# A change to a kernel

A Trainium2 kernel in raw Bass. Each change is traced through the code before it is run; then its result is given, and at the end why.

## The inputs

From the reference program:

~~~python
kernel_name = 'mk_metaformer_d4_conv_nchw256_r2_1d916c'
~~~

The reference program's inputs, by name, type and shape:

~~~text
x: float32 [8, 128, 32, 32]
L0_conv_w_off: float32 [27, 128, 3, 3]
L0_conv_b_off: float32 [27]
L0_conv_w_conv: float32 [128, 1152]
L0_ffn_gate_w: float32 [128, 8]
L0_ffn_gate_b: float32 [8]
L0_ffn_W1: float32 [8, 128, 256]
L0_ffn_b1: float32 [8, 256]
L0_ffn_W2: float32 [8, 256, 128]
L0_ffn_b2: float32 [8, 128]
L1_conv_weight: float32 [128, 128, 3, 3]
L1_conv_bias: float32 [128]
L1_ffn_W_gat: float32 [128, 16]
L1_ffn_att_src: float32 [4, 4]
L1_ffn_att_dst: float32 [4, 4]
L1_ffn_b_gat: float32 [16]
L1_ffn_ln_gamma: float32 [16]
L1_ffn_ln_beta: float32 [16]
L1_ffn_W1: float32 [4, 128, 256]
L1_ffn_b1: float32 [4, 256]
L1_ffn_W2: float32 [4, 256, 128]
L1_ffn_b2: float32 [4, 128]
L1_ffn_edge_index: int32 [2, 524288]
L2_conv_W_in: float32 [128, 512]
L2_conv_conv_w: float32 [256, 1, 4]
L2_conv_conv_b: float32 [256]
L2_conv_W_x: float32 [256, 40]
L2_conv_W_dt: float32 [8, 256]
L2_conv_b_dt: float32 [256]
L2_conv_A_log: float32 [256, 16]
L2_conv_D: float32 [256]
L2_conv_W_out: float32 [256, 128]
L2_ffn_router_w: float32 [8, 128]
L2_ffn_w1: float32 [8, 128, 128]
L2_ffn_b1: float32 [8, 128]
L2_ffn_w2: float32 [8, 128, 128]
L2_ffn_b2: float32 [8, 128]
L3_conv_W: float32 [128, 128, 3, 3]
L3_ffn_gate_w: float32 [128, 8]
L3_ffn_gate_b: float32 [8]
L3_ffn_w1: float32 [8, 128, 512]
L3_ffn_b1: float32 [8, 512]
L3_ffn_w2: float32 [8, 512, 128]
L3_ffn_b2: float32 [8, 128]
~~~

## The kernel

This version passes the check below. Parts that the changes do not touch are left out, as marked.

~~~python
from contextlib import ExitStack
import numpy as np
import concourse.bass as bass
from concourse import mybir
FP32 = mybir.dt.float32
I32 = mybir.dt.int32
U32 = mybir.dt.uint32
BF16 = mybir.dt.bfloat16
ALU = mybir.AluOpType
ACT = mybir.ActivationFunctionType
AX = mybir.AxisListType
P = 128
IMAGES, SIDE = 8, 32
POS = SIDE * SIDE
# ... lines 15 to 17 left out
TILES = TOKENS // P
# ... lines 19 to 30 left out
class Core:
# ... lines 32 to 48 left out
    def image(self, b):
# ... lines 50 to 74 left out
def layernorm(K, tag, eps, padded):
# ... lines 76 to 80 left out
    def view(i, h):
        if padded:
            return K.image(i)[:, 1 + 16 * h:17 + 16 * h, 1:1 + SIDE]
# ... lines 84 to 141 left out
def conv_taps(pe, K, i, h, out, weights):
    for t in range(TAPS):
        ky, kx = t // 3, t % 3
        rhs = K.image(i)[:, 16 * h + ky:16 * h + ky + 16, kx:kx + SIDE]
# ... lines 146 to 208 left out
def deformable(K, tag):
# ... lines 210 to 220 left out
    with ExitStack() as ctx:
        sb = lambda n, shape: ctx.enter_context(nc.sbuf_tensor(f"{tag}_{n}", shape, FP32))
# ... lines 223 to 232 left out
        with nc.Block() as block:
# ... lines 234 to 240 left out
            def _(pe):
                pe.wait_ge(loaded, 96)
                pe.sem_inc(used, 2)
                with pe.Fori(0, IMAGES) as i:
# ... lines 245 to 247 left out
                    for h in range(2):
                        for t in range(TAPS):
                            rhs = K.image(i)[:, 16 * h + t // 3:16 * h + t // 3 + 16, t % 3:t % 3 + SIDE]
# ... lines 251 to 279 left out
            def _(act):
                act.wait_ge(loaded, 96)
                act.sem_inc(abs_done, 2)
                with act.Fori(0, IMAGES) as i:
                    for k in range(ZN):
                        c, j = k // ZS, k % ZS
                        act.wait_ge(z_made, i * ZN + k + 1)
                        act.copy(z[:, c, j * ZW:(j + 1) * ZW], z_bank[k % 4][:, 0:ZW]).then_inc(z_copied, 1)
# ... lines 288 to 297 left out
            def _(dve):
# ... lines 299 to 304 left out
                with dve.Fori(0, IMAGES) as i:
                    link = Link(dve, chain, i * 2 * STEPS)
                    dve.tensor_copy(img[:, :].rearrange("p (y x) -> p y x", x=SIDE), K.image(i)[:, 1:1 + SIDE, 1:1 + SIDE]).then_inc(img_ready, 1)
# ... lines 308 to 331 left out
def moe(K, tag, E, F, kind, names):
# ... lines 333 to 338 left out
    with ExitStack() as ctx:
        sb = lambda n, shape, dt=FP32: ctx.enter_context(nc.sbuf_tensor(f"{tag}_{n}", shape, dt))
        gT = sb("gT", [E, TOKENS])
        L = sb("L", [P, TILES, E])
        with ExitStack() as inner:
# ... lines 344 to 347 left out
            hotT = sc("hotT", [E, TOKENS]) if kind == "first" else None
            zero = sc("zero", [E, 1]) if kind == "first" else None
# ... lines 350 to 352 left out
            turns = [(L, gT)] + ([(hot1, hotT)] if kind == "first" else [])
            with nc.Block() as block:
# ... lines 355 to 379 left out
                def _(act):
# ... lines 381 to 383 left out
                    for _, dst in turns:
                        for g in range(BLOCKS):
                            act.wait_ge(turned, n + 1)
                            act.copy(dst[:, g * BLK:(g + 1) * BLK], K.bank[1 + n % 2][0:E, :]).then_inc(copied, 1)
                            n += 1
                @block.vector
                def _(dve):
# ... lines 391 to 407 left out
                    else:
# ... lines 409 to 422 left out
                        if kind == "first":
# ... lines 424 to 437 left out
                    if kind == "first":
# ... lines 439 to 453 left out
        with nc.Block() as block:
# ... lines 455 to 463 left out
                with pe.Fori(0, IMAGES) as i:
                    for h in range(2):
                        n = i * 2 + h
                        cols = bass.ds(i * POS + h * BLK, BLK)
                        pe.wait_ge(added, n + 1)
                        for k in range(STEPS + LAG):
                            if k < STEPS:
                                e = k // C
                                if k % C == 0 and e >= 3:
                                    pe.wait_ge(hid_gated, n * STEPS + (e - 2) * C)
                                pe.matmul(h_bank[k % 3][:, :], w1[:, e, (k % C) * P:(k % C + 1) * P], K.pad[:, cols], start=True, stop=True).then_inc(hid_ready, 1)
                                if k % C == 0:
                                    pe.matmul(gate_bank[e % 3][:, :], K.ident[0:E, e:e + 1].broadcast_to([E, P]), gT[:, cols], start=True, stop=True).then_inc(gate_spread, 1)
                            if k >= LAG:
                                j = k - LAG
                                pe.wait_ge(hid_gated, n * STEPS + j + 1)
                                pe.matmul(y_bank[h][:, :], w2[:, j, :], hg[j % 3][:, :], start=(j == 0), stop=False)
                        pe.matmul(y_bank[h][:, :], b2[:, :], gT[:, cols], start=False, stop=True).then_inc(y_ready, 1)
            @block.scalar
            def _(act):
                act.wait_ge(wload, 64)
                with act.Fori(0, IMAGES) as i:
                    for h in range(2):
                        n = i * 2 + h
                        for k in range(STEPS):
                            act.wait_ge(hid_ready, n * STEPS + k + 1)
                            act.activation(hid[k % 3][:, :], h_bank[k % 3][:, :], ACT.Relu if kind == "first" else ACT.Gelu, bias=b1[:, k:k + 1]).then_inc(act_done, 1)
            @block.vector
            def _(dve):
                dve.sem_inc(added, 2)
                with dve.Fori(0, IMAGES) as i:
                    for h in range(2):
                        n = i * 2 + h
                        for k in range(STEPS):
                            e = k // C
                            dve.wait_ge(gate_spread, n * E + e + 1)
                            dve.wait_ge(act_done, n * STEPS + k + 1)
                            dve.tensor_tensor(hg[k % 3][:, :], hid[k % 3][:, :], gate_bank[e % 3][:, :], ALU.mult).then_inc(hid_gated, 1)
                        dve.wait_ge(y_ready, n + 1)
                        blk = K.x[:, bass.ds(i * POS + h * BLK, BLK)]
                        if kind == "first":
                            link = Link(dve, ychain, n * 7, apart=True)
                            y = y_bank[h][:, :]
                            clean, tested, other = [f[:, :] for f in fix]
                            dve.wait_ge(added, n + 2)
                            link(dve.tensor_copy(other, y))
                            link(dve.tensor_tensor(tested, other, other, ALU.is_equal))
                            link(dve.tensor_scalar(other, y, -1e4, 1e4, ALU.max, ALU.min))
                            link(dve.memset(clean, 0.0))
                            link(dve.copy_predicated(clean, tested.bitcast(U32), other))
                            link(dve.tensor_scalar(tested, y, 0.0, 0.0, ALU.mult, ALU.is_equal))
                            link(dve.copy_predicated(clean, tested.bitcast(U32), y))
                            dve.tensor_tensor(blk, blk, clean, ALU.add).then_inc(added, 1)
                            continue
                        if kind == "norm2":
                            link = Link(dve, ychain, n)
                            link(dve.tensor_tensor(blk, blk, K.pad[:, bass.ds(i * POS + h * BLK, BLK)], ALU.add))
                        dve.tensor_tensor(blk, blk, y_bank[h][:, :], ALU.add).then_inc(added, 1)
D_INNER, D_STATE, D_CONV, DT_RANK = 256, 16, 4, 8
HALVES = D_INNER // P
DIRECTIONS = 4
DT_ROWS = 96
def flipped(t, d):
    g = t.rearrange("p (y x) -> p y x", x=SIDE)
    if d == 0:
        return g
    if d == 1:
        return g[:, :, ::-1]
    return g[:, ::-1, :] if d == 2 else g[:, ::-1, ::-1]
def state_space(K, tag):
    nc, a = K.nc, K.a
    sem = lambda name: K.sem(f"{tag}_{name}")
    EXP_AND_LN = "natural_log_exp_and_others"
    STEPS, STATES_AHEAD, RING = HALVES * D_STATE, 2, 4
    loaded, const_ready, chain_v, chain_a = sem("loaded"), sem("const_ready"), sem("chain_vector"), sem("chain_act")
    made, freed = sem("shared_bank_made"), sem("shared_bank_freed")
    xm_ready, first_tap, conv_done, xs_ready = sem("xm_ready"), sem("first_tap"), sem("conv_done"), sem("xs_ready")
    low_ready, coarse_ready, rest_ready, finer_ready, split_done = sem("low_ready"), sem("coarse_ready"), sem("rest_ready"), sem("finer_ready"), sem("split_done")
    log_ready, dt_ready, prepared, sg_ready = sem("log_ready"), sem("dt_ready"), sem("prepared"), sem("sg_ready")
    b_ready, c_spread, decay_ready = sem("b_ready"), sem("c_spread"), sem("decay_ready")
# ... lines 544 to 550 stand in the diff
    for d in range(DIRECTIONS):
        for k in range(STEPS):
            if k % HALVES == 0 and not (d == DIRECTIONS - 1 and k == STEPS - HALVES):
                use[d, k] = len(use)
            for name, at in list(PREP.items()) + (list(PREP_IMAGE.items()) if d == DIRECTIONS - 1 else []):
                if at == k:
                    use[d, name] = len(use)
    use[DIRECTIONS - 1, "out"] = len(use)
    use[DIRECTIONS - 1, STEPS - HALVES] = len(use)
    PER_IMAGE = len(use)
    with ExitStack() as ctx:
        sb = lambda n, shape, dt=FP32: ctx.enter_context(nc.sbuf_tensor(f"{tag}_{n}", shape, dt))
        w_in, w_x, w_dt, w_out = sb("w_in", [P, 2 * D_INNER]), sb("w_x", [P, HALVES, DT_ROWS + DT_RANK]), sb("w_dt", [DT_ROWS + DT_RANK, D_INNER]), sb("w_out", [P, HALVES, P])
        conv_w, conv_b, b_dt, dd = sb("conv_w", [P, HALVES, D_CONV]), sb("conv_b", [P, HALVES]), sb("b_dt", [P, HALVES]), sb("d", [P, HALVES])
        decay_rate = sb("decay_rate", [P, HALVES, D_STATE])
        pick = sb("pick", [3 * 32, 32], BF16)
        xm, xp = sb("xm", [P, HALVES, POS]), sb("xp", [P, D_CONV - 1 + POS])
        xs, dt, dtx = [[sb(f"{n}{j}", [P, HALVES, POS]) for j in range(2)] for n in ("xs", "dt", "dtx")]
        rest, coarse = sb("rest", [DT_ROWS + DT_RANK, POS]), sb("coarse", [3 * 32, POS], BF16)
        parts = [sb(f"parts{j}", [3 * 32, POS], BF16) for j in range(2)]
        decay, b_all = [[sb(f"{n}{j}", [P, POS]) for j in range(2)] for n in ("decay", "b_all")]
        st = [sb(f"state{j}", [P, POS]) for j in range(RING)]
        out = [sb(f"weighted{j}", [P, POS]) for j in range(2)]
        y, sg = sb("y", [P, HALVES, POS]), sb("sg", [P, HALVES, POS])
        bank, c_bank, y_bank = K.pair[0], K.pair[1], K.pair[2:4]
        def both(pe, to, rows, pieces):
            for half in range(2):
                cols = slice(half * BLK, (half + 1) * BLK)
                for n, (w, rhs) in enumerate(pieces):
                    last = pe.matmul(to[rows, cols], w, rhs(half), start=(n == 0), stop=(n == len(pieces) - 1))
            return last
        with nc.Block() as block:
            @block.sync
            def _(sp):
                for to, src in ((w_in[:, :], "L2_conv_W_in"), (w_x[:, :, :], "L2_conv_W_x"), (w_dt[DT_ROWS:DT_ROWS + DT_RANK, :], "L2_conv_W_dt"), (w_out[:, :, :], "L2_conv_W_out"),
                                (conv_w[:, :, :], "L2_conv_conv_w"), (conv_b[:, :], "L2_conv_conv_b"), (b_dt[:, :], "L2_conv_b_dt"), (dd[:, :], "L2_conv_D"), (decay_rate[:, :, :], "L2_conv_A_log")):
                    sp.dma_start(to, a[src]).then_inc(loaded, 16)
            @block.gpsimd
            def _(pool):
                pool.memset(xp[:, 0:D_CONV - 1], 0.0).then_inc(const_ready, 1)
                pool.sem_inc(fed, RING)
                def dt_x(q, j, h):
                    pool.wait_ge(dt_ready, q * HALVES + h + 1)
                    pool.nop(nofuse=True)
                    pool.tensor_tensor(dtx[j][:, h, :], dt[j][:, h, :], xs[j][:, h, :], ALU.mult).then_inc(prepared, 1)
                dt_x(0, 0, 0)
                dt_x(0, 0, 1)
                with pool.Fori(0, IMAGES) as i:
                    for d in range(DIRECTIONS):
                        g, j = i * DIRECTIONS + d, d % 2
                        pool.wait_ge(prepared, (g + 1) * HALVES)
                        for k in range(STEPS):
                            s, h = k // HALVES, k % HALVES
                            pool.wait_ge(b_ready, g * D_STATE + s + 1)
# ... lines 605 to 612 stand in the diff
                pe.wait_ge(const_ready, 5)
                pe.sem_inc(summed, 2)
                def project(which, image, n):
                    pe.wait_ge(freed, n)
                    both(pe, bank, slice(0, P), [(w_in[:, which * P:(which + 1) * P], lambda half: K.pad[:, bass.ds(image * POS + half * BLK, BLK)])]).then_inc(made, 1)
                def rows_of(q, j, n):
                    pe.wait_ge(xs_ready, (q + 1) * HALVES)
                    pe.wait_ge(freed, n)
                    both(pe, bank, slice(0, DT_ROWS + DT_RANK), [(w_x[:, h, :], lambda half, h=h: xs[j][:, h, half * BLK:(half + 1) * BLK]) for h in range(HALVES)]).then_inc(made, 1)
                def dt_of(q, h, n):
                    pe.wait_ge(low_ready, q + 1)
                    pe.wait_ge(freed, n)
                    rows = slice(DT_ROWS, DT_ROWS + DT_RANK)
                    both(pe, bank, slice(0, P), [(w_dt[rows, h * P:(h + 1) * P], lambda half: rest[rows, half * BLK:(half + 1) * BLK])]).then_inc(made, 1)
                def spread(to, j, row):
                    return both(pe, to, slice(0, P), [(pick[:, row:row + 1].broadcast_to([3 * 32, P]), lambda half: parts[j][:, half * BLK:(half + 1) * BLK])])
                def spread_b(q, j, s, n):
                    pe.wait_ge(split_done, q + 1)
                    pe.wait_ge(freed, n)
                    spread(bank, j, s).then_inc(made, 1)
                project(0, 0, ahead["xm0"])
                project(1, 0, ahead["xm1"])
                rows_of(0, 0, ahead["dbl"])
                dt_of(0, 0, ahead["dt0"])
                dt_of(0, 1, ahead["dt1"])
                spread_b(0, 0, 0, ahead["b0"])
                spread_b(0, 0, 1, ahead["b1"])
                with pe.Fori(0, IMAGES) as i:
                    for d in range(DIRECTIONS):
                        g, j, base = i * DIRECTIONS + d, d % 2, i * PER_IMAGE + AHEAD
                        for k in range(STEPS + 1):
                            pe.wait_ge(weighted, g * STEPS + k + RING)
                            if k < STEPS and k % HALVES == 0:
                                spread(c_bank, j, D_STATE + k // HALVES).then_inc(c_spread, 1)
                            if k >= 1:
                                s, h = (k - 1) // HALVES, (k - 1) % HALVES
                                if s == 0:
                                    pe.wait_ge(y_out, g * HALVES + h + 1)
                                for half in range(2):
                                    cols = slice(half * BLK, (half + 1) * BLK)
                                    last = pe.matmul(y_bank[h][:, cols], K.ident[:, :], out[(k - 1) % 2][:, cols], start=(s == 0), stop=(s == D_STATE - 1))
                                last.then_inc(summed, 1)
                            if (d, k) in use and not (d == DIRECTIONS - 1 and k == STEPS - HALVES):
                                s = k // HALVES + STATES_AHEAD
# ... lines 657 to 663 stand in the diff
                            if k == PREP["dt0"]:
                                dt_of(g + 1, 0, base + use[d, "dt0"])
                            if k == PREP["dt1"]:
                                dt_of(g + 1, 1, base + use[d, "dt1"])
                    pe.wait_ge(y_gated, i + 2)
                    last_d = DIRECTIONS - 1
                    pe.wait_ge(freed, base + use[last_d, "out"])
                    both(pe, bank, slice(0, P), [(w_out[:, h, :], lambda half, h=h: y[:, h, half * BLK:(half + 1) * BLK]) for h in range(HALVES)]).then_inc(made, 1)
                    spread_b(i * DIRECTIONS + DIRECTIONS, 0, 1, base + use[last_d, STEPS - HALVES])
            @block.scalar
            def _(act):
                act.wait_ge(loaded, 16 * 9)
                act.activation(decay_rate[:, :, :], decay_rate[:, :, :], ACT.Exp).then_inc(chain_a, 1)
                act.wait_ge(chain_a, 1)
                act.mul(decay_rate[:, :, :], decay_rate[:, :, :], -1.0).then_inc(chain_a, 1)
                act.wait_ge(chain_a, 2)
                act.wait_ge(const_ready, 5)
                PER_SEQ = 2 + 3 * HALVES
                at = lambda q, n: q * PER_SEQ + 2 + n
                def link(ins, n):
                    ins.then_inc(chain_a, 1)
                    act.wait_ge(chain_a, n)
                def take_xm(h, image, n):
                    act.wait_ge(made, n + 1)
# ... lines 688 to 697 stand in the diff
                    for h in range(HALVES):
                        act.wait_ge(conv_done, q * HALVES + h + 1)
                        act.activation(xs[j][:, h, :], xs[j][:, h, :], ACT.Silu, bias=conv_b[:, h:h + 1]).then_inc(xs_ready, 1)
                    act.preload_act_table_set(EXP_AND_LN)
                def take_rows(q, j, n, first=False):
                    act.wait_ge(made, n + 1)
                    if not first:
                        act.wait_ge(split_done, q)
# ... lines 706 to 715 stand in the diff
                    act.wait_ge(made, n + 1)
# ... lines 717 to 722 stand in the diff
                def take_b(q, s, n):
                    act.wait_ge(made, n + 1)
                    act.wait_ge(fed, q * STEPS + s * HALVES + 2)
                    act.copy(b_all[s % 2][:, :], bank[:, :]).then_inc(b_ready, 1)
                    act.wait_ge(b_ready, q * D_STATE + s + 1)
# ... lines 728 to 740 stand in the diff
                        g, j, base = i * DIRECTIONS + d, d % 2, i * PER_IMAGE + AHEAD
                        act.wait_ge(dt_ready, (g + 1) * HALVES)
                        for k in range(STEPS):
                            s, h = k // HALVES, k % HALVES
                            act.wait_ge(scanned, g * STEPS + k + 1)
                            act.activation(decay[k % 2][:, :], dt[j][:, h, :], ACT.Exp, scale=decay_rate[:, h, s:s + 1]).then_inc(decay_ready, 1)
                            if h == 0:
                                if k >= HALVES:
                                    n = base + use[d, k - HALVES]
                                else:
                                    n = base + use[d - 1, STEPS - HALVES] if d else base - 1
                                q = (s + 1) // D_STATE
                                take_b(g + q, (s + 1) % D_STATE, n)
                            if d == DIRECTIONS - 1 and k - 2 in (PREP_IMAGE["gate0"], PREP_IMAGE["gate1"]):
                                hh = (k - 2 - PREP_IMAGE["gate0"]) // 2
                                act.wait_ge(made, base + use[d, f"gate{hh}"] + 1)
                                act.wait_ge(y_gated, i + 1)
                                act.activation(sg[:, hh, :], bank[:, :], ACT.Silu).then_inc(sg_ready, 1)
                                act.preload_act_table_set(EXP_AND_LN)
                                act.wait_ge(sg_ready, i * HALVES + hh + 1)
                                act.sem_inc(freed, 1)
# ... lines 762 to 770 stand in the diff
                            if k == PREP["dbl"] + 4:
                                split_rest(g + 1, 1 - j)
# ... lines 773 to 778 stand in the diff
                for m in range(3):
                    dve.tensor_copy(pick[32 * m:32 * m + 32, :], K.ident[32 * m:32 * m + 32, 32 * m:32 * m + 32]).then_inc(const_ready, 1)
                dve.memset(K.pad[:, TOKENS:TOKENS + POS], 0.0).then_inc(const_ready, 1)
                dve.sem_inc(scanned, 2)
                dve.sem_inc(weighted, RING)
                dve.sem_inc(y_out, 2)
                dve.sem_inc(y_gated, 1)
                dve.wait_ge(loaded, 16 * 9)
                dve.wait_ge(const_ready, 5)
                def conv(q, j, h):
                    m = q * HALVES + h
                    dve.wait_ge(first_tap, m + 1)
                    link = Link(dve, chain_v, m * (TAPS_LEFT - 1))
                    for t in range(1, D_CONV):
                        ins = dve.scalar_tensor_tensor(xs[j][:, h, :], xp[:, t:t + POS], conv_w[:, h, t:t + 1], xs[j][:, h, :], ALU.mult, ALU.add)
                        if t < D_CONV - 1:
                            link(ins)
                    ins.then_inc(conv_done, 1)
                def leave_rest(q):
                    dve.wait_ge(coarse_ready, q + 1)
                    dve.tensor_tensor(rest[0:96, :], rest[0:96, :], coarse[:, :], ALU.subtract).then_inc(rest_ready, 1)
                def last_part(q, j):
                    dve.wait_ge(finer_ready, q + 1)
                    dve.tensor_tensor(parts[j][64:96, :], rest[64:96, :], coarse[64:96, :], ALU.subtract).then_inc(split_done, 1)
                def dt_half(q, j, h):
                    dve.wait_ge(log_ready, q * HALVES + h + 1)
                    dve.tensor_tensor(dt[j][:, h, :], dt[j][:, h, :], dtx[j][:, h, :], ALU.add).then_inc(dt_ready, 1)
                def take_y(i, d, h):
                    g, j = i * DIRECTIONS + d, d % 2
                    dve.wait_ge(summed, g * STEPS + STEPS - HALVES + h + 1 + 2)
                    to = flipped(y[:, h, :], d)
                    grid = lambda t: t.rearrange("p (y x) -> p y x", x=SIDE)
                    if d == 0:
                        dve.scalar_tensor_tensor(to, grid(xs[j][:, h, :]), dd[:, h:h + 1], grid(y_bank[h][:, :]), ALU.mult, ALU.add).then_inc(y_out, 1)
                    else:
                        dve.scalar_tensor_tensor(xs[j][:, h, :], xs[j][:, h, :], dd[:, h:h + 1], y_bank[h][:, :], ALU.mult, ALU.add).then_inc(added, 1)
                        dve.wait_ge(added, i * (HALVES * (DIRECTIONS - 1)) + (d - 1) * HALVES + h + 1)
                        dve.tensor_tensor(to, to, grid(xs[j][:, h, :]), ALU.add).then_inc(y_out, 1)
                conv(0, 0, 0)
                conv(0, 0, 1)
                leave_rest(0)
                last_part(0, 0)
                dt_half(0, 0, 0)
                dt_half(0, 0, 1)
                with dve.Fori(0, IMAGES) as i:
                    for d in range(DIRECTIONS):
                        g, j = i * DIRECTIONS + d, d % 2
                        for k in range(STEPS + 1):
                            if k < STEPS:
                                dve.wait_ge(decay_ready, g * STEPS + k + 1)
                                dve.wait_ge(fed, g * STEPS + k + 1 + RING)
                                dve.tensor_tensor_scan(st[k % RING][:, :], decay[k % 2][:, :], st[k % RING][:, :], 0.0, ALU.mult, ALU.add).then_inc(scanned, 1)
                            if d > 0 and k in (1, 2):
                                take_y(i, d - 1, k - 1)
                            if k >= 1:
                                s = (k - 1) // HALVES
                                dve.wait_ge(c_spread, g * D_STATE + s + 1)
# ... lines 836 to 849 stand in the diff
                    dve.wait_ge(y_out, (i + 1) * DIRECTIONS * HALVES + 2)
                    dve.tensor_tensor(y[:, :, :], y[:, :, :], sg[:, :, :], ALU.mult).then_inc(y_gated, 1)
                    dve.wait_ge(made, i * PER_IMAGE + AHEAD + use[DIRECTIONS - 1, "out"] + 1)
                    blk = K.x[:, bass.ds(i * POS, POS)]
                    dve.scalar_tensor_tensor(blk, bank[:, :], 1.0 / DIRECTIONS, blk, ALU.mult, ALU.add).then_inc(freed, 1)
EDGES = 524288
LANE = 128
CHUNK = P * LANE
EC = EDGES // CHUNK
RUNS = EDGES // LANE
COLS = EDGES // P
HEADS, EXPERTS1 = 4, 4
ROW = HEADS * (1 + EXPERTS1)
STATE = HEADS * (2 + EXPERTS1)
NODE_BITS, EDGE_BITS, LANE_BITS = 13, 19, 7
KEY_BASE = 0x20000000
SCAT_SKIP = 1 << 22
def sort_plan():
    plan = []
    for k in range(1, EDGE_BITS + 1):
        if k == LANE_BITS:
            plan.append(("sign", "N", 0, 0, k))
        if k > LANE_BITS:
            plan.append(("turn", "T", 0, 0, k))
            plan += [("stage", "T", j - LANE_BITS, k - LANE_BITS if k < EDGE_BITS else None, k) for j in range(k - 1, LANE_BITS - 1, -1)]
            plan.append(("turn", "N", 0, 0, k))
        for j in range(min(k, LANE_BITS) - 1, -1, -1):
            bit = k if k < LANE_BITS else None if k < 2 * LANE_BITS or k == EDGE_BITS else k - LANE_BITS
            plan.append(("stage", "N", j, bit, k))
    return plan
def compare(dve, src, dst, bit, direction):
    low = 1 << bit
    if direction is None:
        a, b = [t.rearrange("p (m h l) -> p m h l", h=2, l=low) for t in (src, dst)]
        dve.tensor_tensor(b[:, :, 0, :], a[:, :, 0, :], a[:, :, 1, :], ALU.min)
        return dve.tensor_tensor(b[:, :, 1, :], a[:, :, 0, :], a[:, :, 1, :], ALU.max)
    mid = 1 << (direction - 1 - bit)
    a, b = [t.rearrange("p (o d m h l) -> p o d m h l", d=2, m=mid, h=2, l=low) for t in (src, dst)]
    for d in range(2):
        x, z = a[:, :, d, :, 0, :], a[:, :, d, :, 1, :]
        dve.tensor_tensor(b[:, :, d, :, 0, :], x, z, ALU.max if d else ALU.min)
        last = dve.tensor_tensor(b[:, :, d, :, 1, :], x, z, ALU.min if d else ALU.max)
    return last
def sort_edges(K, tag, keys, tables):
    nc, a = K.nc, K.a
    sem = lambda name: K.sem(f"{tag}_{name}")
    loaded, steps, turned, moved = sem("edges_loaded"), sem("steps"), sem("turned"), sem("moved")
    zeros_made, cleared = sem("zeros_made"), sem("tables_cleared")
    plan = sort_plan()
    with ExitStack() as ctx:
        raw = [ctx.enter_context(nc.sbuf_tensor(f"{tag}_raw{j}", [P, COLS], I32)) for j in range(2)]
        sign = ctx.enter_context(nc.sbuf_tensor(f"{tag}_sign", [P, LANE_BITS], FP32))
        ZERO_ROWS = 64
        zeros = ctx.enter_context(nc.sbuf_tensor(f"{tag}_zeros", [P, ZERO_ROWS * max(t.shape[1] for t in tables)], FP32))
        PREP = 9
        with nc.Block() as block:
            @block.sync
            def _(sp):
                for j in range(2):
                    sp.dma_start(raw[j][:, :], a["L1_ffn_edge_index"][j].rearrange("(p f) -> p f", p=P)).then_inc(loaded, 16)
                sp.dma_start(sign[:, :], a["sort_sign"]).then_inc(loaded, 16)
                sp.wait_ge(zeros_made, 1)
                for table in tables:
                    n, width = EDGES // P // ZERO_ROWS, ZERO_ROWS * table.shape[1]
                    sp.dma_start(table.rearrange("(p n e) f -> p n (e f)", p=P, n=n), zeros[:, 0:width].unsqueeze(1).broadcast_to([P, n, width])).then_inc(cleared, 16)
                sp.wait_ge(cleared, 16 * len(tables))
            @block.gpsimd
            def _(pool):
                pool.memset(zeros[:, :], 0.0).then_inc(zeros_made, 1)
            @block.tensor
            def _(pe):
                n, cur, turns = PREP, 0, 0
                for what, layout, bit, direction, k in plan:
                    if what == "turn":
                        pe.wait_ge(steps, n)
                        if turns:
                            pe.wait_ge(moved, 2 * turns)
                        for q in range(4):
                            for c in range(8):
                                at = (8 * q + c) * P
# ... lines 930 to 934 left out
            def move(eng, scalar, layout, k, q, dst):
                out, src = dst[:, q * 8 * P:(q + 1) * 8 * P], K.pair[q][:, :]
                if layout == "T" and LANE_BITS <= k - 1 < 2 * LANE_BITS:
                    low = 1 << (k - 1 - LANE_BITS)
                    o, s = [t.rearrange("p (m d l) -> p m d l", d=2, l=low) for t in (out, src)]
                    if scalar:
                        eng.copy(o[:, :, 0, :], s[:, :, 0, :])
# ... lines 942 to 947 left out
                return eng.copy(out, src) if scalar else eng.tensor_copy(out, src)
# ... lines 949 to 991 left out
def graph_attention(K, tag):
# ... lines 993 to 998 left out
    with ExitStack() as ctx:
        sb = lambda n, shape, dt=FP32: ctx.enter_context(nc.sbuf_tensor(f"{tag}_{n}", shape, dt))
        count, first, end = sb("count", [P, TILES]), sb("first", [P, TILES]), sb("end", [P, TILES])
# ... lines 1002 to 1004 left out
        with ExitStack() as outer:
            src_idx = outer.enter_context(nc.sbuf_tensor(f"{tag}_src_idx", [P, EC + 2, LANE], I32))
            dstf = outer.enter_context(nc.sbuf_tensor(f"{tag}_dstf", [P, EC + 2, LANE], FP32))
            with ExitStack() as inner:
                keys = [inner.enter_context(nc.sbuf_tensor(f"{tag}_keys{j}", [P, COLS], FP32)) for j in range(2)]
                at = sort_edges(K, tag + "s", keys, (dst_at_start, edge_rows))
                count_edges(K, tag + "c", keys[at], keys[1 - at], src_idx, dstf, count, first, end, chunks)
            node_tables(K, tag + "t", h, asrc, adst, node_rows, dst_rows)
            place_starts(K, tag + "p", count, first, adst, dst_at_start)
            edge_pass(K, tag + "e", src_idx, dstf, node_rows, dst_rows, dst_at_start, edge_rows, runs, chunks)
        join_runs(K, tag + "j", runs, run_rows)
        node_scores(K, tag + "n", count, first, end, h, asrc, adst, edge_rows, run_rows)
# ... lines 1017 to 1020 left out
def count_edges(K, tag, keys, lo, src_idx, dstf, count, first, end, chunks):
# ... lines 1022 to 1028 left out
    with ExitStack() as ctx:
        sb = lambda n, shape, dt=FP32: ctx.enter_context(nc.sbuf_tensor(f"{tag}_{n}", shape, dt))
# ... lines 1031 to 1036 left out
        with nc.Block() as block:
# ... lines 1038 to 1060 left out
            def _(dve):
# ... lines 1062 to 1106 left out
                link(dve.tensor_tensor_scan(first[:, :], total[:, :], zero[:, :], 0.0, ALU.add, ALU.add))
                link(dve.tensor_tensor(first[:, :], first[:, :], total[:, :], ALU.subtract))
                link(dve.tensor_tensor(first[:, :], first[:, :], K.bank[2][:, 0:TILES], ALU.add))
                link(dve.tensor_tensor(end[:, :], first[:, :], count[:, :], ALU.add))
def node_tables(K, tag, h, asrc, adst, node_rows, dst_rows):
# ... lines 1112 to 1115 left out
    with ExitStack() as ctx:
        sb = lambda n, shape, dt=FP32: ctx.enter_context(nc.sbuf_tensor(f"{tag}_{n}", shape, dt))
# ... lines 1118 to 1146 left out
def place_starts(K, tag, count, first, adst, dst_at_start):
# ... lines 1148 to 1150 left out
    with ExitStack() as ctx:
        t = ctx.enter_context(nc.sbuf_tensor(f"{tag}_t", [P, TILES], FP32))
        idx = ctx.enter_context(nc.sbuf_tensor(f"{tag}_idx", [P, TILES], I32))
        with nc.Block() as block:
            @block.vector
            def _(dve):
                link = Link(dve, chain)
                link(dve.tensor_scalar(t[:, :], count[:, :], 0.0, float(SCAT_SKIP), ALU.is_equal, ALU.mult))
                link(dve.tensor_tensor(idx[:, :], t[:, :], first[:, :], ALU.add))
# ... lines 1160 to 1166 left out
def edge_pass(K, tag, src_idx, dstf, node_rows, dst_rows, dst_at_start, edge_rows, runs, chunks):
# ... lines 1168 to 1172 left out
    with ExitStack() as ctx:
        sb = lambda n, shape, dt=FP32: ctx.enter_context(nc.sbuf_tensor(f"{tag}_{n}", shape, dt))
# ... lines 1175 to 1291 left out
def join_runs(K, tag, runs, run_rows):
# ... lines 1293 to 1296 left out
    with ExitStack() as ctx:
# ... lines 1298 to 1301 left out
        with nc.Block() as block:
# ... lines 1303 to 1322 left out
            def _(act):
                n = 0
                for s in range(4):
                    for q in range(GROUPS):
                        act.wait_ge(turned, n + 1)
                        act.copy(t[s][:, q * 8 * P:(q + 1) * 8 * P], K.pair[n % 4][0:ROW, :]).then_inc(taken, 1)
# ... lines 1329 to 1360 left out
def node_scores(K, tag, count, first, end, h, asrc, adst, edge_rows, run_rows):
# ... lines 1362 to 1366 left out
    with ExitStack() as ctx:
        sb = lambda n, shape, dt=FP32: ctx.enter_context(nc.sbuf_tensor(f"{tag}_{n}", shape, dt))
# ... lines 1369 to 1375 left out
        with nc.Block() as block:
# ... lines 1377 to 1394 left out
            def _(dve):
# ... lines 1396 to 1401 left out
                link(dve.scalar_tensor_tensor(has_c[:, :], run_f[:, :], float(LANE), first[:, :], ALU.mult, ALU.is_gt))
# ... lines 1403 to 1445 left out
def metaformer(nc, a, stages=None):
    with ExitStack() as ctx:
        K = Core(nc, a, ctx)
        start(K)
        run = {
# ... lines 1451 to 1461 left out
            "l3f": lambda: (layernorm(K, "l3t", 1e-5, False),
                            moe(K, "l3f", 8, 512, "first", ("L3_ffn_w1", "L3_ffn_b1", "L3_ffn_w2", "L3_ffn_b2", "L3_ffn_gate_w", "L3_ffn_gate_b"))),
# ... lines 1464 to 1468 left out
def layouts(v):
# ... lines 1470 to 1491 left out
    for n in ("L2_conv_conv_b", "L2_conv_b_dt", "L2_conv_D"):
        out[n] = inner(v[n])[:, :, 0].copy()
    out["L1_ffn_att"] = np.broadcast_to(np.stack([v["L1_ffn_att_src"].reshape(-1), v["L1_ffn_att_dst"].reshape(-1)]), (P, 2, 16)).copy()
    out["L1_ffn_gat"] = np.broadcast_to(np.stack([v["L1_ffn_b_gat"], v["L1_ffn_ln_gamma"], v["L1_ffn_ln_beta"]]), (P, 3, 16)).copy()
    out["sort_sign"] = (1.0 - 2.0 * ((np.arange(P)[:, None] >> np.arange(LANE_BITS)) & 1)).astype(f32)
    out["column_number"] = np.broadcast_to(np.arange(P, dtype=f32), (P, P)).copy()
# ... lines 1498 to 1502 left out
    for n in ("L0_ffn_gate_b", "L3_ffn_gate_b"):
        out[n] = np.broadcast_to(v[n], (P, v[n].size)).copy()
    out["identity"] = np.eye(P, dtype=f32)
    for e in (4, 8):
        out[f"index{e}"] = np.broadcast_to(np.arange(e, dtype=f32) - 64, (P, TILES, e)).copy()
# ... lines 1508 to 1518 left out
~~~

## The check

Each version is built for the chip and then run in the instruction-level simulator with its race detector on. The run must end, and the outputs must be finite and agree with the reference within bounds. A version can fail by a data race, a semaphore race, a deadlock, NaN or inf, wrong values, a read of memory that it has not written, or a refusal by the build. The simulator fills memory that was never written with NaN and refuses most reads of bytes that still belong to an earlier tile. The race detector takes semaphore waits and drains, with what follows from them, as order. Queue order serves between TensorE's matmuls and transposes, except in the row-tile case below; on another engine it does not order a compute instruction's write after an earlier compute instruction's read, whatever the distance. It also counts as data races, when nothing orders them, two engines on one PSUM bank and 32-partition quadrant, reads included; two matmuls from different row tiles of one tiling mode into one bank and quadrant; and two Pool instructions in which different Q7 cores both read or both write the same 16 partitions, the cores being counted from each operand's start partition. A wait on an engine's compute instruction covers its earlier compute instructions. Most reads of SBUF or PSUM bytes last written under another tensor's name are refused, padding included.

## Change 1, to the kernel above

~~~diff
--- before.py
+++ after.py
@@ -544,7 +544,7 @@
     fed, scanned, weighted, summed = sem("fed"), sem("scanned"), sem("weighted"), sem("summed")
     y_out, y_gated, added = sem("y_out"), sem("y_gated"), sem("added")
     PREP = {"dbl": 17, "dt0": 21, "dt1": 23}
-    PREP_IMAGE = {"xm0": 1, "xm1": 3, "gate0": 5, "gate1": 7}
+    PREP_IMAGE = {"xm0": 1, "xm1": 3, "gate0": 9, "gate1": 11}
     ahead = {name: n for n, name in enumerate(("xm0", "xm1", "dbl", "dt0", "dt1", "b0", "b1"))}
     AHEAD = len(ahead)
     use = {}
@@ -605,8 +605,8 @@
                             pool.wait_ge(weighted, g * STEPS + k + 1)
                             pool.nop(nofuse=True)
                             pool.tensor_tensor(st[k % RING][:, :], dtx[j][:, h, :], b_all[s % 2][:, :], ALU.mult).then_inc(fed, 1)
-                            if k in (27, 29):
-                                dt_x(g + 1, 1 - j, (k - 27) // 2)
+                            if k in (28, 30):
+                                dt_x(g + 1, 1 - j, (k - 28) // 2)
             @block.tensor
             def _(pe):
                 pe.wait_ge(loaded, 16 * 9)
@@ -657,7 +657,7 @@
                                 q = s // D_STATE
                                 spread_b(g + q, j if q == 0 else 1 - j, s % D_STATE, base + use[d, k])
                             if d == DIRECTIONS - 1 and k in PREP_IMAGE.values():
-                                name, which, image = {1: ("xm0", 0, i + 1), 3: ("xm1", 1, i + 1), 5: ("gate0", 2, i), 7: ("gate1", 3, i)}[k]
+                                name, which, image = {1: ("xm0", 0, i + 1), 3: ("xm1", 1, i + 1), 9: ("gate0", 2, i), 11: ("gate1", 3, i)}[k]
                                 project(which, image, base + use[d, name])
                             if k == PREP["dbl"]:
                                 rows_of(g + 1, 1 - j, base + use[d, "dbl"])
@@ -688,10 +688,11 @@
                     act.copy(xm[:, h, :], bank[:, :]).then_inc(xm_ready, 1)
                     act.wait_ge(xm_ready, image * HALVES + h + 1)
                     act.sem_inc(freed, 1)
-                def begin_conv(q, d, j, h, first=False):
+                def turn_xm(q, d, h, first=False):
                     if not (first and h == 0):
                         act.wait_ge(conv_done, q * HALVES + h)
                     link(act.copy(xp[:, D_CONV - 1:].rearrange("p (y x) -> p y x", x=SIDE), flipped(xm[:, h, :], d)), at(q, h + 1))
+                def first_product(q, j, h):
                     act.wait_ge(y_out, q * HALVES)
                     act.mul(xs[j][:, h, :], xp[:, 0:POS], conv_w[:, h, 0:1]).then_inc(first_tap, 1)
                 def silu_xs(q, j):
@@ -706,10 +707,10 @@
                     act.copy(rest[:, :], bank[0:DT_ROWS + DT_RANK, :]).then_inc(low_ready, 1)
                     act.wait_ge(low_ready, q + 1)
                     act.sem_inc(freed, 1)
-                    act.copy(parts[j][0:32, :], rest[0:32, :])
                     act.copy(coarse[:, :], rest[0:96, :]).then_inc(coarse_ready, 1)
                 def split_rest(q, j):
                     act.wait_ge(rest_ready, q + 1)
+                    act.copy(parts[j][0:32, :], coarse[0:32, :])
                     act.copy(parts[j][32:64, :], rest[32:64, :])
                     act.copy(coarse[64:96, :], rest[64:96, :]).then_inc(finer_ready, 1)
                 def take_dt(q, j, h, n):
@@ -717,6 +718,7 @@
                     act.activation(dt[j][:, h, :], bank[:, :], ACT.Relu, bias=b_dt[:, h:h + 1])
                     link(act.activation(dtx[j][:, h, :], bank[:, :], ACT.Abs, bias=b_dt[:, h:h + 1]), at(q, 3 + 3 * h))
                     act.sem_inc(freed, 1)
+                def log_dt(q, j, h):
                     link(act.activation(dtx[j][:, h, :], dtx[j][:, h, :], ACT.Exp, scale=-1.0), at(q, 4 + 3 * h))
                     act.activation(dtx[j][:, h, :], dtx[j][:, h, :], ACT.Ln, bias=1.0).then_inc(log_ready, 1)
                     act.sem_inc(chain_a, 1)
@@ -728,13 +730,15 @@
                     act.sem_inc(freed, 1)
                 take_xm(0, 0, ahead["xm0"])
                 take_xm(1, 0, ahead["xm1"])
-                begin_conv(0, 0, 0, 0, first=True)
-                begin_conv(0, 0, 0, 1, first=True)
+                for h in range(HALVES):
+                    turn_xm(0, 0, h, first=True)
+                    first_product(0, 0, h)
                 silu_xs(0, 0)
                 take_rows(0, 0, ahead["dbl"], first=True)
                 split_rest(0, 0)
-                take_dt(0, 0, 0, ahead["dt0"])
-                take_dt(0, 0, 1, ahead["dt1"])
+                for h in range(HALVES):
+                    take_dt(0, 0, h, ahead[f"dt{h}"])
+                    log_dt(0, 0, h)
                 take_b(0, 0, ahead["b0"])
                 with act.Fori(0, IMAGES) as i:
                     for d in range(DIRECTIONS):
@@ -762,9 +766,11 @@
                             if d == DIRECTIONS - 1 and k - 2 in (PREP_IMAGE["xm0"], PREP_IMAGE["xm1"]):
                                 hh = (k - 2 - PREP_IMAGE["xm0"]) // 2
                                 take_xm(hh, i + 1, base + use[d, f"xm{hh}"])
-                            if k in (6, 12):
-                                begin_conv(g + 1, (d + 1) % DIRECTIONS, 1 - j, (k - 6) // 6)
-                            if k == 16:
+                            if k in (6, 10):
+                                turn_xm(g + 1, (d + 1) % DIRECTIONS, (k - 6) // 4)
+                            if k in (7, 11):
+                                first_product(g + 1, 1 - j, (k - 7) // 4)
+                            if k == 15:
                                 silu_xs(g + 1, 1 - j)
                             if k == PREP["dbl"] + 2:
                                 take_rows(g + 1, 1 - j, base + use[d, "dbl"])
@@ -773,6 +779,8 @@
                             if k in (PREP["dt0"] + 2, PREP["dt1"] + 2):
                                 hh = (k - 2 - PREP["dt0"]) // 2
                                 take_dt(g + 1, 1 - j, hh, base + use[d, f"dt{hh}"])
+                            if k in (24, 26):
+                                log_dt(g + 1, 1 - j, (k - 24) // 2)
             @block.vector
             def _(dve):
                 TAPS_LEFT = D_CONV - 1
@@ -836,14 +844,14 @@
                                 dve.wait_ge(scanned, g * STEPS + k + 2)
                                 dve.wait_ge(summed, g * STEPS + k)
                                 dve.tensor_tensor(out[(k - 1) % 2][:, :], st[(k - 1) % RING][:, :], c_bank[:, :], ALU.mult).then_inc(weighted, 1)
-                            if k in (8, 14):
-                                conv(g + 1, 1 - j, (k - 8) // 6)
+                            if k in (8, 12):
+                                conv(g + 1, 1 - j, (k - 8) // 4)
                             if k == 20:
                                 leave_rest(g + 1)
-                            if k == 22:
+                            if k == 23:
                                 last_part(g + 1, 1 - j)
-                            if k in (25, 27):
-                                dt_half(g + 1, 1 - j, (k - 25) // 2)
+                            if k in (26, 28):
+                                dt_half(g + 1, 1 - j, (k - 26) // 2)
                     for h in range(HALVES):
                         take_y(i, DIRECTIONS - 1, h)
                     dve.wait_ge(sg_ready, (i + 1) * HALVES)
~~~

### Trace

1. The diff, hunk by hunk.
 - `PREP_IMAGE`: gate0 and gate1 move from 5/7 to 9/11, which renumbers `use`.
 - Pool: `dt_x` moves from k 27/29 to 28/30 (dt, xs, dtx; `dt_ready`, `prepared`).
 - PE: the dictionary keys of the gate projections become 9/11 (`bank`, `made`, `freed`).
 - Act: `begin_conv` splits into `turn_xm` (xm to xp, `chain_a`) and `first_product` (xp to xs, `y_out`, `first_tap`).
 - Act: the write of `parts[j][0:32]` moves from `take_rows`, where it came from rest, to `split_rest`, where it comes from coarse.
 - Act: `take_dt` splits, leaving Exp and Ln in `log_dt`.
 - Act prologue: loops in place of the calls.
 - Act schedule: turn 6/10, product 7/11, silu 15, log 24/26.
 - DVE schedule: conv 8/12, `last_part` 23, `dt_half` 26/28.

2. Bank numbering. `use[d, k]` is filled for each even k, and names are added when `at == k`. For d=3 the order is 0, xm0(1), 2, xm1(3), 4, 6, 8, gate0(9), 10, gate1(11), 12, and so on. PE visits the same order. Act consumes an even use at k+2 through `use[d, k - HALVES]`, and gates at `k - 2` in (9, 11), so at 11 and 13. The sequence is use 8 at Act 10, gate0 at 11, use 10 at 12, gate1 at 13. `hh = (k - 2 - 9)//2` gives 0 and 1. One `freed` increment per use follows the order, so the counts agree.

3. Can a gate block in its new place? PE step 9 waits `freed` through use 8, given by Act 10. Act 10 waits `scanned` g·32+11, which with 2 preset means scans 0..8. It then waits for `made` of PE step 8. PE step 9 issues its `summed` before `project`, so DVE step 11 is not starved: its product needs `summed` g·32+11, preset 2, so sums 0..8, the last from PE step 9. Act 11 waits gate0 from PE 9. `y_gated` i+1 is met by the previous image. No cycle. K.pad for image i has no writer in the loop.

4. `turn_xm` and xp. For h=0 it waits `conv_done` 2q, all earlier convolutions; for h=1 it waits 2q+1. Each conv waits for its `first_tap`, so the earlier `act.mul` read of xp is also finished before the overwrite. The prologue's h=0 has no earlier reader, and `const_ready` 5 covers the Pool memset. The copy is linked at(q,1) or at(q,2), so the mul one step later sees complete bytes.

5. Does the earlier xp write escape a guard that `y_out` gave? `act.wait_ge(y_out, q * HALVES)` now stands only before the mul. `take_y` touches xs, y and y_bank, never xp or xm. With q=g+1 and 2 preset, the wait needs 2g calls, all directions through g-1; the last are at DVE k=1,2, or at an image's end for d=0. Since xs[1-j] is last used by `take_y` of g-1, the mul stays guarded.

6. xm at d=3. `take_xm` runs at k=3 and 5, before turns at 6 and 10. Its overwrite follows d=2's linked turn copies, already complete. The next image's first direction therefore reads the new xm.

7. Conv liveness. DVE 8 waits for Act 7's product, and Act 7 needs only scan 5. Act 10 waits for conv 0 at DVE 8. DVE 12 waits for Act 11's product, which follows gate0 when d=3; gate0 needs PE 9, hence Act 10. Act 15 waits `conv_done` 2q+2 from DVE 12. PE 17 then needs `xs_ready`. All point backwards. `chain_v` still counts from m·2 in ascending m.

8. The coarse move. `take_rows` writes coarse[0:96] as bf16 of rest and increments `coarse_ready`; DVE subtracts and increments `rest_ready`. `split_rest` waits for that and then copies coarse[0:32]. By then rest[0:32] holds the remainder, but the new source is coarse, still the first bf16 part. The following write covers coarse[64:96], disjoint partitions. The value equals the old `act.copy` from rest.

9. Who may see parts[0:32] too early, or lose coarse too soon? `finer_ready` rides on the last Act copy and covers the new copy; DVE's `last_part` then raises `split_done`, which PE waits for in `spread_b`. The next write to coarse waits `split_done` q in `take_rows`. PE reads of parts[1-j] in direction g-1 precede the PE matmul whose `made` Act has taken before k=21. Both sides are ordered. The bf16 copy starts at partition 0 in SBUF, legal for ScalarE.

10. `last_part` at DVE 23 waits for Act 21. PE first asks for `split_done` g+2 at step 28, where 14+2 = 16. DVE 23 does not depend on PE 28.

11. `chain_a` by hand for sequence q, base 8q+2: turns 1 and 2, Abs0 3 (k=23), Exp0 4 and the plain increment 5 (k=24), Abs1 6 (k=25), Exp1 7 and 8 (k=26). The links ask for 3+3h and 4+3h, so 3, 4, 6, 7. `PER_SEQ` is 2+6 = 8. In the prologue the loop gives the same order. Had both Abs come before either Exp, the numbers would break; k=24 separates them.

12. Abs is waited for inside `take_dt`, before `freed`, which also covers the preceding Relu. Exp a step later reads complete dtx; Ln is in place after the Exp link. Nothing else touches the same half of dtx[1-j] between: Pool feeds from dtx[j]. Decay reads dt[j], and `b_all` is separate.

13. The dt chain: DVE 26 waits for Ln0 from Act 24, DVE 28 for Ln1 from Act 26. Act 26 needs scans to 24 and its take of PE use 24. Pool at k=28 first issues fed 28, then waits for DVE 26, which needs only fed 26. At k=30 it waits for DVE 28, needing fed 28, already issued. `prepared` gains two per direction before the next `pool.wait_ge(prepared, (g + 1) * HALVES)`. No cycle, and indices (28-28)//2 and (30-28)//2 give 0 and 1.

14. Table sets. Silu at 11, 13 and 15 is each followed by the `EXP_AND_LN` preload, before log at 24/26. The Trainium skill's page "ScalarE: Activation LUTs" says cheap functions such as relu, copy and abs appear in every set, so the turns and Abs are unaffected.

15. Weighing. Counts, presets and orders close for prologue, middle and last directions; no new buffer appears. The riskiest new access is the Act read of coarse[0:32] in `split_rest`; `act.wait_ge(rest_ready, q + 1)` orders it after the write, and `split_done` protects it from the next overwrite. The forecast is a pass.

Verdict before the run: it passes the check (chance of passing: 94 in 100).

### Result

The version passed the check.

## Why change 1 passed

A near version failed with a data race:

~~~text
RaceCondition: Single-core race (core 0)
READ(l2c_coarse) without proper synchronization with prior op WRITE(l2c_coarse) which is Activation instruction #2182, but this READ is only synchronized with Activation instructions through #2181.
Prior Instruction I-11296 : ACT TensorCopy out=[dt.bfloat16@l2c_coarse_set:[[1024, 96], [1, 1024]]] in=[dt.float32@l2c_rest_set:[[1024, 96], [1, 1024]]]  update:S[l2c_coarse_ready]++1
Current Instruction I-11297 : ACT TensorCopy out=[dt.bfloat16@l2c_parts0_set:[[1024, 32], [1, 1024]]] in=[dt.bfloat16@l2c_coarse_set:[[1024, 32], [1, 1024]]] 
~~~

From that version to this one:

~~~diff
--- before.py
+++ after.py
@@ -710,6 +710,6 @@
                     act.copy(coarse[:, :], rest[0:96, :]).then_inc(coarse_ready, 1)
                 def split_rest(q, j):
+                    act.wait_ge(rest_ready, q + 1)
                     act.copy(parts[j][0:32, :], coarse[0:32, :])
-                    act.wait_ge(rest_ready, q + 1)
                     act.copy(parts[j][32:64, :], rest[32:64, :])
                     act.copy(coarse[64:96, :], rest[64:96, :]).then_inc(finer_ready, 1)
~~~

The riskiest place is the new source of `act.copy(parts[j][0:32, :], coarse[0:32, :])`. The copy that fills coarse, ending in `.then_inc(coarse_ready, 1)`, runs on the same engine just before it in the prologue, and queue order does not make its bytes visible.

In this version `act.wait_ge(rest_ready, q + 1)` stands first in `split_rest`. DVE raises `rest_ready` only from the subtract in `leave_rest`, and that subtract follows `dve.wait_ge(coarse_ready, q + 1)`. So the wait implies that the write of coarse is complete.

The near version differs only in placing the parts copy before that wait. Its message names that pair: I-11296 writes `l2c_coarse` and updates `l2c_coarse_ready`, and I-11297 reads `l2c_coarse` into `l2c_parts0`, synchronized only through #2181 while the write is #2182.

The rule comes from the message and the check. The Trainium skill's "VectorE: DVE Perf Modes" also reports a stale same-engine read for a ScalarE accumulator output used as the next op's `scale`; whether the near version's pair does harm on the chip was not run.

The trace in hindsight. The forecast was right. Steps 8 and 15 decided it, by tying the coarse read to `act.wait_ge(rest_ready, q + 1)`; the near version's message confirms that this wait is what orders it. The result also settles, for the simulator, the moved schedule of steps 3, 7 and 13 and the `chain_a` count of step 11. The lines for `freed` in step 3 and for the preloads in step 14 are all printed, in the kernel or in the diff; the class `Link`, on which the `chain_v` count of step 7 rests, is left out.

To carry over. When a ScalarE copy is given a new source that the same engine has just written, check that a wait implying that write's completion stands before the copy, even if the wait is reached through another engine.
